# A change to a kernel

A Trainium2 kernel in Tile. Each change is traced through the code before it is run; then its result is given, and at the end why.

## The inputs

From the reference program:

~~~python
kernel_name = 'mk_gnn_preln_d1_gnn_r8_08bc4e'
_drawn_inputs = setup_inputs
def setup_inputs(seed: int=0):
    np.random.seed(seed)
    _w = jnp.asarray
    def _rec_inputs():
        import jax
        import jax.numpy as jnp
        _gk = jax.random.key(seed)
        x = -0.0003713 + 1 * jax.random.normal(jax.random.fold_in(_gk, 1), (12500, 128), jnp.float32)
        _s = jax.random.randint(jax.random.fold_in(_gk, 2), (200000,), 0, 12500, jnp.int32)
        _d = jax.random.randint(jax.random.fold_in(_gk, 3), (200000,), 0, 12500, jnp.int32)
        _loop = jnp.arange(12500, dtype=jnp.int32)
        src = jnp.concatenate([_s, _d, _loop])
        dst = jnp.concatenate([_d, _s, _loop])
        _o = jnp.argsort(dst, stable=True)
        src = src[_o]
        dst = dst[_o]
        edge_attr_48 = -4.21973e-05 + 0.999841 * jax.random.normal(jax.random.fold_in(_gk, 12), (412500, 48), jnp.float32)
        return (x, src, dst, edge_attr_48)
    x, src, dst, edge_attr_48 = _rec_inputs()
    def _L0_gnn_setup():
        import jax, jax.numpy as jnp
        import numpy as np
        N_NODES = 12500
        N_EDGES = 200000
        NODE_DIM = 128
        EDGE_DIM = 48
        GLOBAL_DIM = 64
        N_GRAPHS = 64
        HIDDEN = 256
        key = jax.random.key(seed)
        ks = jax.random.split(key, 9)
        nodes = jax.random.normal(ks[0], (N_NODES, NODE_DIM), dtype=jnp.float32)
        edges = jax.random.normal(ks[1], (N_EDGES, EDGE_DIM), dtype=jnp.float32)
        edge_index = jax.random.randint(ks[2], (2, N_EDGES), 0, N_NODES, dtype=jnp.int64)
        batch = jnp.sort(jax.random.randint(ks[3], (N_NODES,), 0, N_GRAPHS, dtype=jnp.int64))
        graph_globals = jax.random.normal(ks[4], (N_GRAPHS, GLOBAL_DIM), dtype=jnp.float32)
        in_dim = NODE_DIM + EDGE_DIM + GLOBAL_DIM
        s1 = 1.0 / np.sqrt(in_dim)
        s2 = 1.0 / np.sqrt(HIDDEN)
        W1 = jax.random.uniform(ks[5], (in_dim, HIDDEN), minval=-s1, maxval=s1, dtype=jnp.float32)
        b1 = jax.random.uniform(ks[6], (HIDDEN,), minval=-s1, maxval=s1, dtype=jnp.float32)
        W2 = jax.random.uniform(ks[7], (HIDDEN, NODE_DIM), minval=-s2, maxval=s2, dtype=jnp.float32)
        b2 = jax.random.uniform(ks[8], (NODE_DIM,), minval=-s2, maxval=s2, dtype=jnp.float32)
        return {'nodes': nodes, 'edges': edges, 'edge_index': edge_index, 'batch': batch, 'graph_globals': graph_globals, 'W1': W1, 'b1': b1, 'W2': W2, 'b2': b2}
    _L0_gnn_all = _L0_gnn_setup()
    _L0_gnn_in = {k: v for k, v in _L0_gnn_all.items() if k in ('graph_globals', 'W1', 'b1', 'W2', 'b2')}
    del _L0_gnn_all
    return {'x': x, 'src': src, 'dst': dst, 'edge_attr_48': edge_attr_48, 'L0_gnn_graph_globals': _L0_gnn_in['graph_globals'], 'L0_gnn_W1': _L0_gnn_in['W1'], 'L0_gnn_b1': _L0_gnn_in['b1'], 'L0_gnn_W2': _L0_gnn_in['W2'], 'L0_gnn_b2': _L0_gnn_in['b2']}
def setup_inputs(seed=0):
    import zlib
    import numpy as np
    out = dict(_drawn_inputs(seed))
    spreads = {}
    factors = {'L0_gnn_b1': 4.149}
    for name, (base, spread) in spreads.items():
        noise = np.random.default_rng([zlib.crc32(name.encode()), seed]).standard_normal(out[name].shape)
        drawn = base * np.exp(spread * noise) if base else spread * noise
        out[name] = jnp.asarray(drawn.astype(out[name].dtype))
    for name, factor in factors.items():
        out[name] = (out[name] * factor).astype(out[name].dtype)
    return out
~~~

## The kernel

This version passes the check below. Parts that the changes do not touch are left out, as marked.

~~~python
from contextlib import ExitStack
from itertools import groupby
import concourse.bass as bass
import concourse.tile as tile
from concourse import mybir
from concourse.bass import ds
from concourse._compat import with_exitstack
from concourse.masks import make_identity
F32 = mybir.dt.float32
I32 = mybir.dt.int32
AF = mybir.ActivationFunctionType
OP = mybir.AluOpType
# ... lines 13 to 17 left out
T = 6
CE = P * T
CG = 4
GE = CG * CE
GI = 11
IE = GI * GE
IN = 1024
BN = 512
R = 4
ZR = 2
DF = 3
GSTEP = 93
BACK = 46
WIN = 186
V = 28
ROW = 320
LEAD = 24
NV = 32
# ... lines 36 to 42 stand in the diff
    for bank, lo, hi in ((0, 0, BN), (1, BN, 2 * BN), (0, 2 * BN, 3 * BN)):
        s, e = max(a, lo), min(a + WIN, hi)
        if s < e:
            out.append((bank, s - lo, s - a, e - s))
    return out
class Flow:
    def __init__(self, nc, tc):
        self.nc, self.tc = nc, tc
        self.of = {"PE": nc.tensor, "ACT": nc.scalar, "DVE": nc.vector, "POOL": nc.gpsimd, "SP": nc.sync}
        self.seq = []
        self.at = None
    def op(self, eng, name, reads, writes, emit, dma=False, late=None, other=None):
        self.seq.append(dict(eng=eng, name=name, r=tuple(reads), w=tuple(writes), emit=emit, dma=dma, it=self.at, late=late or {}, other=other))
    def chain(self, eng, name, reads, writes, *fns):
        for n, fn in enumerate(fns):
            self.op(eng, f"{name}.{n}", reads, writes, lambda i, fn=fn: [fn()])
    def order(self, loop):
        lo, hi = loop
        writer, readers, count = {}, {}, {}
        domain = lambda o: "D:" + o["name"] if o["dma"] else o["eng"]
        knows = {e: {} for e in self.of}
        self.body, self.ahead = {}, {e: {} for e in self.of}
        self.first = {}
        for n, o in enumerate(self.seq):
# ... lines 67 to 69 left out
            self.first.setdefault(o["name"], o)
        inside = lambda o: o["it"] is not None and lo <= o["it"] <= hi
        aside = {}
        names = {o["name"] for o in self.seq if inside(o)}
        for o in self.seq:
            e = o["eng"]
            if inside(o) and o["name"] in self.skip:
# ... lines 77 to 80 left out
            def learn(d):
                if d["name"] in self.skip and inside(d):
# ... lines 83 to 95 left out
            if inside(o):
                for name, back in self.body.get(o["name"], []):
                    for d in self.at_name(name, o["it"] - back):
                        learn(d)
            for n in sorted(deps, reverse=True):
                d = deps[n]
                if max(known.get(domain(d), -1), known.get("W:" + d["name"], -1)) >= d["n"]:
                    continue
                if domain(d) == e == domain(o) == "PE":
                    continue
                if not inside(o):
                    o["waits"].append(d)
                elif d["name"] in names:
                    self.body.setdefault(o["name"], []).append((d["name"], o["it"] - d["it"]))
                else:
                    self.ahead[e][d["name"]] = max(self.ahead[e].get(d["name"], 0), d["count"])
# ... lines 112 to 120 left out
        waited |= {n for w in self.body.values() for n, _ in w} | {n for w in self.ahead.values() for n in w}
        made, self.sem, self.rank = {}, {}, {}
        for o in self.seq:
            n = o["name"]
            if n not in waited:
                continue
            key = n if n in names or o["dma"] else o["eng"]
            if key not in made:
                made[key] = [self.tc.alloc_semaphore(key.replace(".", "_")), 0]
# ... lines 130 to 133 left out
        self.at_lo = {o["name"]: o["count"] for o in self.seq if o["it"] == lo}
# ... lines 135 to 137 left out
        self.given = {n: k + (n in self.skip) for n, k in self.extra.items()}
    def at_name(self, name, it):
        if not hasattr(self, "index"):
            self.index = {}
        if len(self.index) == 0:
            for o in self.seq:
                self.index.setdefault((o["name"], o["it"]), []).append(o)
        return [o for o in self.index.get((name, it), []) if "knew" in o]
    def unit(self, name):
        return 16 if self.first[name]["dma"] else 1
    def prepare(self, eng):
        for n, k in sorted(self.given.items()):
            if k and self.first[n]["eng"] == eng:
                self.of["ACT" if eng == "PE" else eng].sem_inc(self.sem[n], k * self.unit(n))
    def emit(self, o, waits, i, form=None):
        eng = self.of[o["eng"]]
        late = [(o["late"][n], s, v) for n, s, v in waits if n in o["late"]]
        waits = [(s, v) for n, s, v in waits if n not in o["late"]]
# ... lines 156 to 158 left out
        made = (o["emit"] if form is None else o["other"][form])(i)
        if waits and not alone:
            made[0]._wait_ge(*waits[0])
        for k, s, v in late:
# ... lines 163 to 167 left out
    def straight(self, some):
        for o in some:
            self.emit(o, [(d["name"], self.sem[d["name"]], self.value(d)) for d in o["waits"]], o["it"])
    def run(self):
        lo, hi = self.loop
        nc = self.nc
        start = [o for o in self.seq if o["it"] is None or o["it"] < lo]
        body = [o for o in self.seq if o["it"] == lo]
        end = [o for o in self.seq if o["it"] is not None and o["it"] > hi]
        soon = [o for o in start if o["eng"] == "ACT" and o["dma"] and not o["waits"]]
        self.straight(soon)
        for e in self.of:
            self.prepare(e)
        self.straight([o for o in start if o["eng"] != "PE" and o not in soon])
        regs = {}
        for o in body:
            for n, back in self.body.get(o["name"], []):
                u = self.unit(n)
                key = (o["eng"], u, (self.at_lo[n] - lo - back + self.extra[n]) * u)
                if key not in regs:
                    regs[key] = self.of[o["eng"]].alloc_register(f"w_{o['eng']}_{len(regs)}")
        def zero(e):
            for (f, u, v), r in regs.items():
                if e == f:
                    self.of[e].reg_mov(r, v + lo * u)
        def ahead(e, late=False):
            for n, c in sorted(self.ahead[e].items()):
                if (e == "PE" and n in self.weights) == late:
                    self.of[e].wait_ge(self.sem[n], (self.rank[n, c] + self.extra[n]) * self.unit(n))
        def repeat(o, i, form=None):
            waits = []
            for n, back in self.body.get(o["name"], []):
                u = self.unit(n)
                waits.append((n, self.sem[n], regs[(o["eng"], u, (self.at_lo[n] - lo - back + self.extra[n]) * u)]))
            self.emit(o, waits, i, form)
        def count(e):
            for (f, u, _), r in regs.items():
                if e == f:
                    self.of[e].reg_add(r, r, u)
        others = [e for e in self.of if e != "PE"]
        for e in others:
            zero(e)
            ahead(e)
        until = {o["name"]: o["it"] for o in self.seq if o["it"] is not None and lo <= o["it"] <= hi}
        with nc.Fori(lo, hi + 1, 1, engines=[self.of[e].engine for e in others]) as i:
            for e in others:
                mine = [o for o in body if o["eng"] == e]
                for (until_, other, skip), some in groupby(mine, lambda o: (until[o["name"]], tuple(sorted(o["other"] or {})), o["name"] in self.skip)):
                    some = list(some)
                    with ExitStack() as last:
                        if other or until_ < hi:
                            last.enter_context(self.of[e].If(i < min(other, default=until_ + 1)))
                        if skip:
                            last.enter_context(self.of[e].If(i > lo))
                        for o in some:
                            repeat(o, i)
                    for k in other:
                        with self.of[e].If(i == k):
                            for o in some:
                                repeat(o, i, k)
                count(e)
        own = [o for o in body if o["eng"] == "PE"]
        pe = nc.tensor
        j = pe.alloc_register("turn")
        blocks = {}
        def part(name, over, come=True):
            if come:
                pe.br("pe_" + name)
            blocks[name] = nc.switch_bb("pe_" + name, parent=blocks[over]) if over in blocks else nc.switch_bb("pe_" + name)
            blocks.setdefault(None, blocks[name].parent)
        def either(under, yes, no, turned=None):
            if turned == "IS_GE":
                pe.br_cmp(j, under, "pe_" + no, "pe_" + yes, turned)
# ... lines 241 to 315 stand in the diff
        part("after", "both1", False)
        self.straight(end)
def general(tc, x, dst, edge_attr, graph_globals, W1, b1, W2, b2, out):
    nc = tc.nc
    N, D = x.shape
    E, DE = edge_attr.shape
    G = graph_globals.shape[1]
    H = W1.shape[1]
    NCH = -(-E // CE)
    NFULL = E // CE
    TAIL = E - NFULL * CE
    TP = TAIL // T
    NB = -(-NCH // P)
    NH = H // P
    WA = 64
    with tc.tile_pool(name="any", bufs=1) as ap, tc.tile_pool(name="ps_any", bufs=1, space=PSUM) as pp:
        ident = ap.tile([P, P], F32, name="g_ident")
        make_identity(nc, ident)
# ... lines 334 to 340 left out
        lo_row = ap.tile([1, NB * P], I32, name="g_lo")
        hi_row = ap.tile([1, NB * P], I32, name="g_hi")
# ... lines 343 to 346 left out
        def block(c, rows):
            at = slice(c, c + rows) if isinstance(c, int) else ds(c, rows)
            nc.vector.tensor_copy(df[:rows], di[:rows])
            nc.vector.tensor_reduce(sp[:rows, 0:1], df[:rows], AX.X, OP.min)
            nc.vector.tensor_reduce(sp[:rows, 1:2], df[:rows], AX.X, OP.max)
            nc.vector.tensor_scalar(sp[:rows], sp[:rows], 0.0, float(N - 1), OP.max, OP.min)
            nc.vector.tensor_scalar(df[:rows], df[:rows], sp[:rows, 0:1], None, OP.subtract)
            for s, row in ((0, lo_row), (1, hi_row)):
                pr = pp.tile([1, P], F32, name="g_pr")
                nc.tensor.transpose(pr[:, :rows], sp[:rows, s:s + 1], ident[:rows, :rows])
                nc.vector.tensor_copy(row[:, at], pr[:, :rows])
            for t in range(T):
                pt = pp.tile([P, P], F32, name="g_pt")
                nc.tensor.transpose(pt[:, :rows], dv[:rows, t, :], ident[:rows, :rows])
                nc.scalar.copy(rel[:, at, t], pt[:, :rows])
        with tc.For_i(0, (NB - 1) * P, P) as c:
            nc.sync.dma_start(di, dst[ds(c * CE, P * CE)].rearrange("(c e) -> c e", e=CE))
            block(c, P)
        b = (NB - 1) * P
        full, rows = NFULL - b, NCH - b
        nc.sync.dma_start(di[:full], dst[b * CE:NFULL * CE].rearrange("(c e) -> c e", e=CE))
        if full < rows:
            n = CE // TAIL
            with nc.allow_non_contiguous_dma(reason="one row"):
                nc.sync.dma_start(
                    di[full:rows, :n * TAIL].rearrange("a (n e) -> a n e", e=TAIL),
                    dst[None, None, E - TAIL:E].to_broadcast([1, n, TAIL]))
                nc.sync.dma_start(di[full:rows, n * TAIL:], dst[None, E - TAIL:E - TAIL + CE - n * TAIL])
        block(b, rows)
        def windows(ev, rv, c):
            lo, hi = [nc.values_load(row[0:1, c], min_val=0, max_val=N - 1,
                                     skip_runtime_bounds_check_because="clamped to 0..N-1 on the chip")
# ... lines 379 to 381 left out
            with tc.For_i(lo, hi + 1, WA) as at:
                at = nc.s_assert_within(at, 0, N - 1, skip_runtime_bounds_check_because="at most hi")
# ... lines 384 to 390 left out
                nc.vector.tensor_tensor(aggT[:, ds(at, WA)], aggT[:, ds(at, WA)], ps, OP.add)
# ... lines 392 to 400 left out
        w1h = ap.tile([D, H], F32, name="g_w1h")
        w1a = ap.tile([DE, H], F32, name="g_w1a")
        w1u = ap.tile([G, H], F32, name="g_w1u")
        w2 = ap.tile([P, NH, D], F32, name="g_w2")
        b1_sb = ap.tile([P, NH], F32, name="g_b1")
        u = ap.tile([G, 1], F32, name="g_u")
        b2_sb = ap.tile([P, D], F32, name="g_b2")
        bias = ap.tile([P, NH], F32, name="g_bias")
        nc.sync.dma_start(w1h, W1[0:D])
        nc.sync.dma_start(w1a, W1[D:D + DE])
        nc.sync.dma_start(w1u, W1[D + DE:D + DE + G])
# ... lines 412 to 415 left out
        nc.sync.dma_start(b2_sb, b2[None, :].to_broadcast([P, D]))
# ... lines 417 to 422 left out
        def mlp(a, m):
            xt = ap.tile([P, D], F32, name="g_x")
# ... lines 425 to 434 left out
            xn = ap.tile([P, D], F32, name="g_xn")
            nc.scalar.activation(xn[:m], xt[:m], AF.Relu, bias=sh[:m], scale=sc[:m])
            pt = pp.tile([P, P], F32, name="g_pt")
            nc.tensor.transpose(pt[:, :m], xn[:m], ident[:m, :m])
# ... lines 439 to 444 left out
            for k in range(NH):
                ph = pp.tile([P, P], F32, name="g_ph")
                nc.tensor.matmul(ph[:, :m], w1h[:, k * P:(k + 1) * P], hT[:, :m], start=True, stop=False)
                nc.tensor.matmul(ph[:, :m], w1a[:, k * P:(k + 1) * P], ag[:, :m], start=False, stop=True)
                nc.scalar.activation(hid[:, k, :m], ph[:, :m], AF.Relu, bias=bias[:, k:k + 1])
            po = pp.tile([P, D], F32, name="g_po")
            for k in range(NH):
                nc.tensor.matmul(po[:m], hid[:, k, :m], w2[:, k], start=(k == 0), stop=(k == NH - 1))
            ot = ap.tile([P, D], F32, name="g_ot")
# ... lines 454 to 474 left out
):
    nc = tc.nc
    N, D = x.shape
    E, DE = edge_attr.shape
    G = graph_globals.shape[1]
    H = W1.shape[1]
    NH = H // P
    NIT = E // IE
    NCH = -(-E // CE)
    NFULL = E // CE
# ... lines 485 to 487 left out
    NB = -(-NCH // P)
# ... lines 489 to 498 left out
    const = sbufs.enter_context(tc.tile_pool(name="const", bufs=1))
# ... lines 500 to 502 left out
    S = [bank("s0"), bank("s1")]
    agg = [bank("ax"), bank("ay")]
    pt = bank("pt")
    ph = [bank("ph0"), bank("ph1")]
    po = bank("po")
    lead = const.tile([P, LEAD], F32)
    wide = [const.tile([P, len(p) * CG, ROW], F32, name=f"e{s}") for s, p in enumerate(SLOTS)]
    e = [w[:, :, :T * DE] for w in wide]
# ... lines 511 to 518 left out
    edge = [(j, frm, w, bk, at) for j, g in enumerate(SLOTS[-1]) for bk, at, frm, w in pieces(g)]
# ... lines 520 to 526 left out
    xt = [const.tile([P, r, D], F32, name=f"x{k}") for k, r in two]
    xn = [const.tile([P, r, D], F32, name=f"xn{k}") for k, r in two]
# ... lines 529 to 535 left out
    RD = R * D
    hold = [const.tile([P, (NIT + 2) * RD], F32, name=f"hold{k}") for k in ("a", "b")]
    x0 = [hold[1][:, (8 + k) * RD:(9 + k) * RD].rearrange("p (r d) -> p r d", d=D) for k in range(2)]
    assert (NB + DF) * CE <= NIT * RD
    ssr = const.tile([P, 2, DE], F32)
    w1h = const.tile([D, H], F32)
    w1a = const.tile([P, H], F32)
    w1u = const.tile([G + 1, H], F32)
    w2 = const.tile([P, NH, D], F32)
    u = const.tile([G + 1, 1], F32)
    b2_sb = const.tile([P, D], F32)
    b2_row = const.tile([1, D], F32)
    ones = const.tile([1, P], F32)
    bias = const.tile([P, NH], F32)
    ident = const.tile([P, P], F32)
# ... lines 551 to 562 left out
    di = [spare[:, b * CE:(b + 1) * CE].bitcast(I32) for b in range(NB)]
    df = [spare[:, (NB + k) * CE:(NB + k + 1) * CE] for k in range(DF)]
    fc = [const.tile([P, 1], F32, name=f"fc{k}") for k in range(NB)]
    mf_all = const.tile([P, NB * P // CG], F32)
    mf = [mf_all[:, k * P // CG:(k + 1) * P // CG] for k in range(NB)]
    vv = const.tile([P, NB * P // CG], F32)
# ... lines 569 to 572 left out
    A, B, Z = 0, 1, 2
    def dma(eng, name, reads, writes, dst_ap, src_ap, other=None):
        def emit(i):
            with nc.allow_non_contiguous_dma(reason="small pieces"):
                return [f.of[eng].dma_start(dst_ap(i) if callable(dst_ap) else dst_ap, src_ap(i) if callable(src_ap) else src_ap)]
        op(eng, name, reads, writes, emit, dma=True, other=other)
    def load_dst(b, tail=False):
        rows = min(P, NCH - b * P)
# ... lines 581 to 583 left out
        if not tail:
            dma("SP", f"ld{b}", [], [k], d[:full], dst[b * P * CE:(b * P + full) * CE].rearrange("(c e) -> c e", e=CE))
        elif full < rows:
            n = CE // TAIL
            dma("SP", f"ld{b}r", [], [k + "r"], d[full:rows, :n * TAIL].rearrange("a (n e) -> a n e", e=TAIL),
                dst[None, None, E - TAIL:E].to_broadcast([1, n, TAIL]))
            dma("SP", f"ld{b}s", [], [k + "s"], d[full:rows, n * TAIL:], dst[None, E - TAIL:E - TAIL + CE - n * TAIL])
    def span(ap, i, a, n):
        return ap[ds(a(i), n)] if not isinstance(i, int) else ap[a(i):a(i) + n]
    def load_e(s, j, only=None):
        for k, g in enumerate(SLOTS[s]):
            if only not in (None, k):
                continue
# ... lines 597 to 599 left out
    def load_rest():
        at = (NIT * GI + 1) * GE
        dma("SP", "lez", [], ["e0.0", "e0.1"], e[0][:, :FULL], edge_attr[at:at + FULL * CE].rearrange("(c p t) d -> p c (t d)", p=P, t=T))
# ... lines 603 to 605 left out
    def load_x(k, n, eng="ACT"):
        rest = lambda i: [f.of[eng].dma_start(xt[A][:, :ZR].rearrange("p r d -> p (r d)"), x[N - P * ZR:].rearrange("(p r) d -> p (r d)", r=ZR))]
        none = lambda i: [f.of[eng].nop(nofuse=True)]
        dma(eng, f"lx{k}", [], [f"x{k}"], xt[k].rearrange("p r d -> p (r d)"),
            lambda i: rows_of(x, i, lambda i: (i + n) % NIT * IN + k * BN, P, R), other={NIT - n: rest if k == A else none})
    def store(name, k, j, eng="SP"):
        dma(eng, name, [f"hold{k}.{j}"], [], rows_of(out, j, lambda j: j * IN + k * BN, P, R), hold[k][:, (j + 1) * RD:(j + 2) * RD])
    def store_z():
        q = Z0 + RP - RP % 16
        for tag, lo, hi, eng in (("", Z0, q, "SP"), ("t", q, P, "ACT")):
            dma(eng, "soz" + tag, [f"hold{A}.{NIT}"], [], out[N - (P - lo) * ZR:N - (P - hi) * ZR].rearrange("(p r) d -> p (r d)", r=ZR),
                hold[A][lo:hi, (NIT + 1) * RD:(NIT + 1) * RD + ZR * D])
    flat = base.rearrange("p i g -> p (i g)")
    def dst_shape(b):
        rows = min(P, NCH - b * P)
        return rows, min(P // CG, NG - b * P // CG), b * P // CG
    def dst_1(b):
        rows, n, g0 = dst_shape(b)
        d = di[b]
        k = f"di{b}"
        src = [k] + ([k + "r", k + "s"] if b == NB - 1 else [])
        op("DVE", f"fc{b}", src, [f"fc{b}"], lambda i: [nc.vector.tensor_copy(fc[b][:rows], d[:rows, 0:1])])
        k = b % DF
        op("DVE", f"df{b}", src + [f"fc{b}"], [f"df{k}"], lambda i: [
            nc.vector.tensor_scalar(df[k][:rows], d[:rows], fc[b][:rows], (V - 1) / 2, OP.subtract, OP.subtract)])
        op("DVE", f"mf{b}", [f"fc{b}", "m4", "mfz"], [f"mf{b}"], lambda i: [nc.vector.tensor_scalar(mf[b][:rows], m4[:rows], fc[b][:rows], None, OP.mult)])
    def dst_2(b):
        rows, n, g0 = dst_shape(b)
        dv = df[b % DF].rearrange("c (p t) -> c t p", t=T)
        rv = rel[:, :, b * P:b * P + rows]
        for t0 in range(0, T, 3):
            key, bk = (("PT", pt), ("PH0", ph[0]), ("PO", po))[(2 * b + t0 // 3) % 3]
            pv = bk[:, :3 * P].rearrange("p (t c) -> p t c", t=3)
            op("PE", f"td{b}.{t0}", [f"df{b % DF}", "ident"], [key],
               lambda i, t0=t0, pv=pv: [nc.tensor.transpose(pv[:, t, :rows], dv[:rows, t0 + t, :], ident[:rows, :rows]) for t in range(3)])
            op("ACT", f"cd{b}.{t0}", [key], [f"rel{b}.{t0}"], lambda i, t0=t0, pv=pv: [nc.scalar.copy(rv[:, t0:t0 + 3], pv[:, :, :rows])])
    def middles():
        op("PE", "of", [f"mf{b}" for b in range(NB)] + ["aq"], ["of"], lambda i: [
            nc.tensor.matmul(agg[0][:, :NG], aq.rearrange("c k n -> c (k n)"), mf_all[:, :NG], start=True, stop=True, skip_group_check=True)])
    def dst_3(key, some):
        g0 = some[0] * (P // CG)
        n = min(NG, (some[-1] + 1) * (P // CG)) - g0
        vs = [f"vv{b}" for b in some]
        op("DVE", f"vv{some[0]}", [key, "base"], vs, lambda i: [
            nc.vector.tensor_tensor(vv[:, g0:g0 + n], agg[0][:, g0:g0 + n], flat[:, g0:g0 + n], OP.subtract)])
        op("DVE", f"of{some[0]}x", vs + ["nmod"], [f"off{b}" for b in some], lambda i: [
            nc.vector.tensor_scalar(off[:, g0:g0 + n], vv[:, g0:g0 + n], nmod, (WIN - V) / 2, OP.add, OP.add)])
    def farthest():
        op("DVE", "fa", [f"rel{b}.{t0}" for b in range(NB) for t0 in (0, 3)], ["far"], lambda i: [nc.vector.tensor_reduce(
            far, rel[:, :, :NCH], AX.XY, OP.max, apply_absolute_value=True)])
    def verdict_0():
        v0 = NG - 1
        live = NV * (NCH - v0 * CG)
        vs = [f"vv{b}" for b in range(NB)]
        op("DVE", "w0", vs, ["worst1"], lambda i: [nc.vector.tensor_reduce(worst[:, 0:1], vv[:, :v0], AX.X, OP.max, apply_absolute_value=True)])
        op("DVE", "w1", vs, ["worst2"], lambda i: [nc.vector.tensor_reduce(worst[:live, 1:2], vv[:live, v0:NG], AX.X, OP.max, apply_absolute_value=True)])
# ... lines 662 to 669 left out
    def verdict_2():
        op("PE", "wt", ["wcol", "ident"], ["S1"], lambda i: [nc.tensor.transpose(S[1][:1, :P], wcol, ident)])
# ... lines 672 to 676 left out
    def fetch(j):
        it = (f.at or 0) + j
        g0, g1 = it * GI + 1, min(NG, (it + 1) * GI + 1)
        m = GI * CG
        blocks = [b for b in range(NB) if b * P < g1 * CG and (b + 1) * P > g0 * CG]
        rv = rel_i.rearrange("p g (c t) -> p (g c) t", t=T)
        at = lambda i: ((i + j) * GI + 1) * CG
        op("DVE", "fr", ["relz"] + [f"rel{b}.{t0}" for b in blocks for t0 in (0, 3)], ["rel_i"], lambda i: [nc.vector.tensor_scalar(
            rv, (rel[:, :, at(i):at(i) + m] if isinstance(i, int) else rel[:, :, ds(at(i), m)]).rearrange("p t c -> p c t"),
            0.0, None, OP.add)])
    def fetch_off(j):
        it = (f.at or 0) + j
        g0, g1 = it * GI + 1, min(NG, (it + 1) * GI + 1)
        blocks = [b for b in range(NB) if b * P < g1 * CG and (b + 1) * P > g0 * CG]
        op("DVE", "fo", ["offz"] + [f"off{b}" for b in blocks], ["off_i"], lambda i: [nc.vector.tensor_scalar(
            off_i, cols(off, i, lambda i: (i + j) * GI + 1, GI), 0.0, None, OP.add)])
    def onehot(name, o, reads, r):
        k, n = r.shape[1], r.shape[2]
        ov = o.rearrange("p (k n) v -> p k n v", k=k)
        op("DVE", f"oh{name}", reads + ["iota_v"], [f"oh{name}"], lambda i: [nc.vector.tensor_tensor(
            ov, iota_v[:, None, None, :].to_broadcast([P, k, n, V]), r[:, :, :, None].to_broadcast([P, k, n, V]), OP.is_equal)])
# ... lines 698 to 703 left out
    def split(name, o, some, reads, value):
        emits, c = [], 0
        for j, frm, w, _, _ in some:
# ... lines 707 to 714 left out
    def place_ends(sides):
        todo = []
        for side in sides:
            sv, pv, some = ((ss[5], pln, near), (ssf, plf, far_))[side]
            c = 0
            for j, frm, w, bk, at in some:
                todo.append((-w, side, sv[:, j], pv[:, c:c + w], bk, at, w))
                c += w
        todo.sort(key=lambda v: (v[0], 1 - v[1]))
        fresh = sides == (1,)
        op("PE", "pc5" + "f" * fresh, [v for side in sides for v in (("ss5", "pln"), ("ssf", "plf"))[side]],
           [f"bk{b}" for b in sorted({v[4] for v in todo})], lambda i: [
            nc.tensor.matmul(agg[bk][HI * bk:HI * bk + DE, at:at + w], sv, pv, start=fresh and n == 0, stop=True, skip_group_check=True)
            for n, (_, _, sv, pv, bk, at, w) in enumerate(todo)], late={"ss5": 1} if 0 in sides else None)
# ... lines 729 to 732 left out
    def add_up(name, k, o, ev, sv, reads, n):
        m = -(-n // CG)
        todo = [(j, t, c) for j in range(m) for t in range(T) for c in range(min(CG, n - j * CG))]
        op("PE", f"su{name}", [f"oh{name}"] + reads, [f"S{k}"], lambda i: [
            nc.tensor.matmul(
                S[k][NV * c:NV * c + V, j * DE:(j + 1) * DE], o[:, (j * CG + c) * T + t], ev[:, j * CG + c, t * DE:(t + 1) * DE],
                start=(t == 0), stop=(t == T - 1), skip_group_check=True)
            for j, t, c in todo], late={f"le{name}.1": CG * T})
# ... lines 741 to 744 left out
    def place(s, fresh=(), part=None):
        groups, sv, pv = SLOTS[s], ss[s], pl[s]
        todo = [(n, j) + v for j, g in enumerate(groups) for n, v in enumerate(pieces(g)) if part is None or v[0] == part]
        todo.sort(key=lambda v: v[2] if len(groups) == 1 else (v[0] if v[1] == 0 else 1 - v[0], v[1]))
        seen = set()
        def emit(i):
            seen.clear()
            out = []
            for _, j, bk, at, frm, w in todo:
                h = HI * bk
                out.append(nc.tensor.matmul(agg[bk][h:h + DE, at:at + w], sv[:, j], pv[:, j, frm:frm + w],
                                            start=bk in fresh and bk not in seen, stop=True, skip_group_check=True))
                seen.add(bk)
            return out
        op("PE", f"pc{s}" + ("" if part is None else f".{part}"), [f"ss{s}", f"pl{s}"], [f"bk{b}" for b in sorted({v[2] for v in todo})], emit)
    def stats(k, front=""):
        src, key = (x0[k], f"xf{k}") if front == "f" else (xt[k], f"x{k}")
        op("DVE", f"st{front}{k}", [key], [f"st{k}"], lambda i: [nc.vector.bn_stats(st[:, k * R + r], src[:, r]) for r in range(R)])
    def variance(front=""):
        s, v = sm, st
        op("DVE", f"sm0{front}", [f"st{k}" for k in (A, B)], ["sma"], lambda i: [
            nc.vector.tensor_tensor(s[:, 0:2], v[:, :, 1:3].rearrange("p r c -> p c r"), v[:, :, 4:6].rearrange("p r c -> p c r"), OP.add)])
        op("DVE", f"sm1{front}", [f"st{k}" for k in (A, B)], ["smb"], lambda i: [
            nc.vector.tensor_tensor(s[:, 2], v[:, :, 1], v[:, :, 4], OP.subtract)])
        f.chain("DVE", f"sm2{front}", ["sma"], ["smb"],
            lambda: nc.vector.tensor_tensor(s[:, 2], s[:, 2], s[:, 2], OP.mult),
            lambda: nc.vector.scalar_tensor_tensor(s[:, 3], s[:, 2], D / 4.0, s[:, 1], OP.mult, OP.add))
    def root(front=""):
        op("ACT", f"sq{front}", ["smb", "eps"], ["sc"], lambda i: [nc.scalar.activation(sc, sm[:, 3], AF.Sqrt, bias=eps, scale=1.0 / D)])
# ... lines 774 to 777 left out
    def norm(k, front="", some=range(R)):
        c = k * R
        src, key = (x0[k], f"xf{k}") if front == "f" else (xt[k], f"x{k}")
        for r in some:
# ... lines 782 to 785 left out
    def add_b(k, n, front="", eng="DVE"):
        src, key = (x0[k], f"xf{k}") if front == "f" else (xt[k], f"x{k}")
        op(eng, f"xb{k}", [key, "b2"] + (["spare"] if k == A and f.at + n > 0 else []), [f"hold{k}.{f.at + n}"], lambda i: [
            f.of[eng].tensor_tensor(held(k, i, n), src, b2_sb[:, None, :].to_broadcast([P, R, D]), OP.add)])
    def turn(k, bk, key, n=R):
        pv = bk.rearrange("p (r c) -> p r c", r=R)
        op("PE", f"tu{k}", [f"xn{k}", "ident"], [key], lambda i: [nc.tensor.transpose(pv[:, r], xn[k][:, r], ident) for r in range(n)])
        op("ACT", f"hT{k}", [key], [f"hT{k}"], lambda i: [nc.scalar.copy(hT[k][:, :n], pv[:, :n])])
# ... lines 794 to 798 left out
    def layer_x(name, key, o, k, a, first=True):
        src = hT[A][:, :ZR, Z0:] if k == Z else hT[k]
        op("PE", f"hh{name}", [f"hT{k % 2}", "w1h"], [key], lambda i: [
            nc.tensor.matmul(o, w1h[:, a * P:(a + 1) * P], src, start=first, stop=False, skip_group_check=True)])
    def layer_e(name, key, o, k, a):
        h = HI * (k % 2)
        op("PE", f"ha{name}", [f"ag{k}", "w1a", "w1b"], [key], lambda i: [
            nc.tensor.matmul(o, w1a[h:h + DE, a * P:(a + 1) * P], ag[k // 2][h:h + DE], start=False, stop=True, skip_group_check=True)])
# ... lines 807 to 810 left out
    middle = [(a, k) + v for a, bs in ((1, (("PT", pt), ("PO", po))), (0, (("PH0", ph[0]), ("PH1", ph[1])))) for k, v in enumerate(bs)]
# ... lines 812 to 814 left out
    def second(k, bk, key, j):
        ov = bk.rearrange("p (r d) -> p r d", r=R)
        op("PE", f"w2{k}", [f"hid{k}.{a}" for a in range(NH)] + ["w2"], [key], lambda i: [
            nc.tensor.matmul(ov[:, r], hid[k][:, a, r], w2[:, a], start=(a == 0), stop=(a == NH - 1)) for r in range(R) for a in range(NH)])
        op("DVE", f"ho{k}", [key] + (["spare"] if k == A else []), [f"hold{k}.{f.at + j}"], lambda i: [
            nc.vector.tensor_tensor(held(k, i, j), ov, held(k, i, j), OP.add)])
    def last_b():
        n = R // 2
        for h, eng, key, bk in ((0, "SP", "PH1", ph[1]), (1, "ACT", "PO", po)):
            ov = bk.rearrange("p (r d) -> p r d", r=R)
            some = slice(h * n, (h + 1) * n)
            op("PE", f"w2{B}.{h}", [f"hid{B}.{a}" for a in range(NH)] + ["w2"], [key], lambda i, h=h, ov=ov: [
                nc.tensor.matmul(ov[:, r], hid[B][:, a, r], w2[:, a], start=(a == 0), stop=(a == NH - 1))
                for r in range(h * n, (h + 1) * n) for a in range(NH)])
            rows = held(B, NIT, -1)[:, some]
            op("DVE", f"ho{B}.{h}", [key, f"hold{B}.{NIT - 1}"], [f"hold{B}.{NIT - 1}.{h}"], lambda i, rows=rows, some=some, ov=ov: [
                nc.vector.tensor_tensor(rows, ov[:, some], rows, OP.add)])
            dma(eng, f"sob{h}", [f"hold{B}.{NIT - 1}.{h}"], [],
                rows_of(out, NIT - 1, lambda j: j * IN + BN, P, R).rearrange("p (r d) -> p r d", r=R)[:, some], rows)
    def second_z(bk, key):
        for r in range(ZR):
            op("PE", f"w2{Z}.{r}", [f"hid{Z}.{a}" for a in range(NH)] + ["w2"], [key], lambda i, r=r: [
                nc.tensor.matmul(bk[:, r * D:(r + 1) * D], hid[Z][:, a, r], w2[:, a], start=(a == 0), stop=(a == NH - 1))
# ... lines 838 to 846 stand in the diff
            load_dst(b)
        load_dst(NB - 1, True)
        dma("SP", "lb2", [], ["b2r"], b2_row, b2[None, :])
        dma("SP", "le5.1", [], ["e5.1"], e[5][:, CG:], edge_attr[:GE].rearrange("(c p t) d -> p c (t d)", p=P, t=T))
        load_e(0, 1, 0)
        load_e(0, 1, 1)
        load_e(1, 1)
        load_x_next(2, "SP")
        dma("SP", "lw1h", [], ["w1h"], w1h, W1[0:D])
        dma("SP", "lw1a", [], ["w1a"], w1a[0:DE], W1[D:D + DE])
        dma("SP", "lw1b", [], ["w1b"], w1a[HI:HI + DE], W1[D:D + DE])
        dma("SP", "lw2", [], ["w2"], w2, W2.rearrange("(a p) d -> p a d", p=P))
        for s in range(2, NS):
            for k in (0, 1):
                if (s, k) != (5, 1) and k < len(SLOTS[s]):
                    load_e(s, 1, k)
        pool = lambda name, w, fn, r=(): op("POOL", name, r, w, lambda i: [fn()])
        pool("id0", ["ident"], lambda: nc.gpsimd.memset(ident, 0.0))
        pool("id1", ["ident"], lambda: nc.gpsimd.affine_select(
            out=ident, in_=ident, compare_op=OP.not_equal, fill=1.0, base=0, pattern=[[-1, P]], channel_multiplier=1), ["ident"])
# ... lines 867 to 876 left out
        op("DVE", "c0", [], ["eps", "zero", "worst1", "worst2"], lambda i: [
            nc.vector.memset(zero, 0.0), nc.vector.memset(eps, EPS), nc.vector.memset(worst, 0.0)])
        op("DVE", "u1", [], ["u1"], lambda i: [nc.vector.memset(u[G:], 1.0), nc.vector.memset(ones, 1.0)])
        op("DVE", "sz", [], ["bk1", "S0", "S1"], lambda i: [
            nc.vector.memset(v, 0.0) for v in (agg[1][:, :DE], S[0][:, :2 * DE], S[1][:, :2 * DE])])
        op("ACT", "c1", ["eps"], ["sc"], lambda i: [nc.scalar.activation(sc[:, 0:1], eps, AF.Sqrt, bias=eps)])
        for k in (A, B):
            dma("ACT", f"lxf{k}", [], [f"xf{k}"], x0[k].rearrange("p r d -> p (r d)"), rows_of(x, 0, lambda i, k=k: k * BN, P, R))
        f.chain("DVE", "nm", [], ["nmod_i", "nmod"],
            lambda: nc.vector.tensor_scalar(nmod_i, nmod_i, NV - 1, None, OP.bitwise_and),
            lambda: nc.vector.tensor_copy(nmod, nmod_i),
            lambda: nc.vector.tensor_scalar(nofar, nmod, float(V), 4096.0, OP.is_ge, OP.mult),
            lambda: nc.vector.tensor_tensor(nmod, nmod, nofar, OP.add))
        op("DVE", "m4", ["ident"], ["m4"], lambda i: [nc.vector.tensor_reduce(m4, ident.rearrange("c (g k) -> c g k", k=CG), AX.X, OP.add)])
        f.chain("DVE", "aq", ["ident"], ["a4", "aq"],
            lambda: nc.vector.tensor_reduce(a4, ident.rearrange("c (g k) -> c k g", k=CG), AX.X, OP.add),
            lambda: nc.vector.tensor_copy(aq, a4[:, :, None].to_broadcast([P, CG, NV])))
        op("DVE", "c3", ["iota_v"], ["iota_v"], lambda i: [nc.vector.tensor_scalar(iota_v, iota_v, 0.5, None, OP.mult)])
# ... lines 895 to 900 stand in the diff
        dma("POOL", "lw1u", [f"fc{NB - 1}"], ["w1u"], w1u[:G], W1[D + DE:D + DE + G])
        dma("POOL", "lu", [f"fc{NB - 1}"], ["u"], u[:G], graph_globals[0:1].rearrange("a g -> g a"))
        dma("POOL", "lb1", [f"fc{NB - 1}"], ["b1"], w1u[G:], b1[None, :])
        stats(B, "f")
        variance("f")
        root("f")
        onehot(5, oh[5][:, q:], ["rel0.0", "rel0.3"], rel[:, :, :CG].rearrange("p t c -> p c t"))
        fetch(1)
        onehots(0)
        onehots(1)
        shift("f")
        op("PE", "su5", ["oh5", "e5.1"], ["bk1"], lambda i: [
            nc.tensor.matmul(agg[1][NV * c:NV * c + V, :DE], oh[5][:, (CG + c) * T + t], e[5][:, CG + c, t * DE:(t + 1) * DE],
# ... lines 914 to 927 stand in the diff
        stats(A, "g")
        stats(B, "g")
        variance("g")
        root("g")
        op("ACT", "ssf", ["bk1", "sc"], ["ssf", "bk1"], lambda i: [nc.scalar.copy(ssf[:, 1], agg[1][:, :DE])])
        dst_3("of", range(NB))
        op("DVE", "bj", ["of"], ["bias"], lambda i: [nc.vector.tensor_scalar(bias, agg[0][:, NG:NG + NH], 0.0, None, OP.add)])
        op("DVE", "spare", [], ["spare", "bk0"] + [f"di{b}" for b in range(NB)] + [f"di{NB - 1}r", f"di{NB - 1}s"] + [f"df{k}" for k in range(DF)],
           lambda i: [nc.vector.memset(spare[:, 0:1], 0.0)])
        op("DVE", "oi", ["off0"], ["off_i"], lambda i: [nc.vector.tensor_copy(off_i[:, GI - 2:], off[:, 0:1].to_broadcast([P, 2]))])
        shift("g")
        for s in (3, 4, 5):
            onehots(s)
    def load_x_next(n, eng="ACT"):
        for k in (A, B):
            load_x(k, n, eng)
    def body(it):
        f.at = it
        def add_slots(*some):
            for s in some:
                sums(s)
                if it < NIT - 1:
                    load_e(s, 1)
        more = it < NIT - 1
        add_slots(0, 1)
        fetch(1)
        onehots(0)
        places_far()
        fetch_off(0)
        places(0)
        places(1)
        stats(A)
        stats(B)
        variance()
        layers(layer_e)
        layers(relu)
        add_slots(2, 3)
        turn(A, pt, "PT")
        turn(B, po, "PO")
        root()
        shift()
        second(A, ph[0], "PH0", -1)
        places(2)
        places(3)
        second(B, ph[1], "PH1", -1)
        places(4)
        places_near()
        add_b(A, 1)
        add_b(B, 1)
        norm(A)
# ... lines 978 to 995 left out
        sums_out(A)
        sums_out(B)
    def epilogue():
        f.at = NIT
# ... lines 1000 to 1002 left out
        for j in range(NIT - 1):
            for k in (A, B):
                store("soh", k, j)
        rest = lambda j, c: P if j * CG + c < FULL else TP
        op("PE", "sur", ["oh0", "oh1", "e0.0", "e0.1", "ezt"], ["S1"], lambda i: [
            nc.tensor.matmul(S[1][NV * c:NV * c + V, j * DE:(j + 1) * DE], oh[j][:rest(j, c), c * T + t], e[0][:rest(j, c), j * CG + c, t * DE:(t + 1) * DE],
                             start=(t == 0), stop=(t == T - 1), skip_group_check=True)
# ... lines 1010 to 1015 left out
        turn(A, S[0], "S0", ZR)
        layers(layer_e)
        place_ends((1,))
        todo = [(j,) + v for j, g in enumerate((1, 2)) for v in pieces(g)]
        op("PE", "pcr", ["ssr", "pl0", "pl1"], ["bk0"], lambda i: [
            nc.tensor.matmul(agg[bk][:DE, at:at + w], ssr[:, j], pl[j][:, 0, frm:frm + w], start=False, stop=True, skip_group_check=True)
            for j, bk, at, frm, w in todo])
# ... lines 1023 to 1027 left out
        for a in range(NH):
            layer_e(f"z{a}", "S0", zr[a], Z, a)
        for a in range(NH):
            relu(f"z{a}", "S0", zr[a], Z, a)
        second(A, ph[0], "PH0", -1)
        store("soa", A, NIT - 1)
        verdict_2()
        second_z(pt, "PT")
        store_z()
        last_b()
        for e_ in f.of:
            op(e_, f"rb{e_}", ["bad"], [], lambda i, e_=e_: [f.of[e_].reg_load(flag_of[f.of[e_].engine], bad[0:1, 0:1])])
    flags = nc.alloc_registers("bad")
    flag_of = {r.engine: r for r in flags}
    prologue()
    for it in range(NIT):
        body(it)
    epilogue()
# ... lines 1046 to 1052 stand in the diff
    f.order((0, NIT - 1))
    tc.mark_branch_hint_location("skip", engines=[ET.PE, ET.DVE])
    with tc.tile_critical(no_gpsimd_drain=True):
        f.run()
    isbad = nc.snap(flags, min_val=0, max_val=1)
    sbufs.close()
    with tc.If(isbad >= 1, label="skip"):
        general(tc, x, dst, edge_attr, graph_globals, W1, b1, W2, b2, out)
_INS = ["x", "dst", "edge_attr_48", "L0_gnn_graph_globals", "L0_gnn_W1", "L0_gnn_b1", "L0_gnn_W2", "L0_gnn_b2"]
_OUTS = [((12500, 128), "float32")]
def kernel(**inputs):
    import numpy as _np
    import concourse.bacc as _bacc
    import concourse.tile as _tile
    from concourse import mybir as _mybir
    from concourse.bass_utils import run_bass_kernel_spmd as _run
    nc = _bacc.Bacc("TRN2", target_bir_lowering=False, num_devices=1)
    arrays, args = {}, []
    for name in _INS:
        a = _np.ascontiguousarray(inputs[name])
        arrays[f"in_{name}_dram"] = a
        args.append(nc.dram_tensor(f"in_{name}_dram", a.shape, _mybir.dt.from_np(a.dtype), kind="ExternalInput").ap())
    for i, (shape, dtype) in enumerate(_OUTS):
        dt = _mybir.dt.from_np(_np.dtype(dtype))
        args.append(nc.dram_tensor(f"out_{i}_dram", shape, dt, kind="ExternalOutput").ap())
# ... lines 1078 to 1082 left out
~~~

## The check

Each version is built for the chip and then run in the instruction-level simulator with its race detector on. The run must end, and the outputs must be finite and agree with the reference within bounds. A version can fail by a data race, a semaphore race, a deadlock, NaN or inf, wrong values, a read of memory that it has not written, or a refusal by the build. The simulator fills memory that was never written with NaN and refuses most reads of bytes that still belong to an earlier tile. Tile gives a tile its slot at its first write; tiles of one tag take their slots in the order in which the code first writes them, while other ready work may be reordered; a deadlock over slots is found when the kernel is built.

## Change 1, to the kernel above

~~~diff
--- before.py
+++ after.py
@@ -36,7 +36,7 @@
 SLOTS = [(1, 6), (2, 7), (3, 8), (5,), (4, 9), (10, 11)]
 NS = len(SLOTS)
 HI = 64
-WARM = 2, 2
+WARM = 1, 3, 1
 def pieces(g):
     a = GSTEP * g - BACK if g < GI else IN - BACK
     out = []
@@ -241,75 +241,58 @@
             else:
                 pe.br_cmp(j, under, "pe_" + yes, "pe_" + no, turned or "IS_LT")
         todo = [o for o in start if o["eng"] == "PE"]
-        a, b = ([o["name"] for o in todo].index(v) for v in self.cuts)
-        def work(n, over, some):
-            part(f"work{n}", over, False)
-            self.straight(some)
-            if n == 2:
+        cut = [0] + [[o["name"] for o in todo].index(v) for v in self.cuts] + [len(todo)]
+        def work(k, over, under, to, other):
+            part(f"work{k}", over, False)
+            pe.reg_mov(j, k + 1)
+            self.straight(todo[cut[k]:cut[k + 1]])
+            if k == 2:
                 ahead("PE")
-            pe.br("pe_gate")
+            either(under, to, other, "IS_GE")
+        own_ = [list(some) for _, some in groupby(own, lambda o: o["name"] in self.skip)]
+        def turn(k):
+            for o in own_[k]:
+                repeat(o, None)
         n = 5
         turns = hi - lo + 1
         pe.reg_mov(j, 0)
         zero("PE")
         part("head", None)
+        either(1, "touch", "work0", "IS_GE")
+        work(0, "head", 2, "brief0", "work1")
+        work(1, "head", 4, "if1", "work2")
+        work(2, "head", 4, "first", "touch")
+        part("touch", "head", False)
+        either(1, "work0", "first")
+        part("first", "head", False)
+        turn(0)
+        part("if0", "first")
+        either(n, "brief0", "whole0")
+        part("whole0", "if0", False)
+        turn(1)
+        pe.br("pe_both0")
+        part("brief0", "head", False)
+        either(2, "work1", "brief0a")
+        part("brief0a", "brief0", False)
+        self.straight(todo[cut[3]:])
         pe.reg_add(j, j, 1)
-        either(2, "early3", "late")
-        part("late", "head", False)
-        either(n, "early", "gate", "IS_GE")
-        part("early", "late", False)
-        either(2, "work0", "early1", "IS_EQ")
-        work(0, "early", todo[:a])
-        part("early1", "early", False)
-        either(3, "work1", "early2", "IS_EQ")
-        work(1, "early1", todo[a:b])
-        part("early2", "early1", False)
-        either(4, "work2", "early3", "IS_EQ")
-        work(2, "early2", todo[b:])
-        part("early3", "head", False)
-        either(2, "head", "early4")
-        part("early4", "early3", False)
-        pe.br("pe_gate")
-        part("gate", "head", False)
-        either(n, "if0", "first", "IS_GE")
-        part("first", "gate", False)
-        at, k = "first", 0
-        for skip, some in groupby(own, lambda o: o["name"] in self.skip):
-            some = list(some)
-            if not skip:
-                for o in some:
-                    repeat(o, None)
-                continue
-            part(f"if{k}", at if k else "gate")
-            at = f"if{k}"
-            if k == 0:
-                either(n + 1, "brief0", "whole0", "IS_GE")
-                part("whole0", at, False)
-                for o in some:
-                    repeat(o, None)
-                pe.br("pe_both0")
-                part("brief0", at, False)
-                either(3, "head", "brief0a")
-                part("brief0a", "brief0", False)
-                either(n, "if1", "both0", "IS_GE")
-                part("both0", at, False)
-            else:
-                either(n + 1, "brief1", "whole1")
-                part("brief1", at, False)
-                either(4, "head", "brief1a")
-                part("brief1a", "brief1", False)
-                either(n, "tail", "brief1b")
-                part("brief1b", "brief1a", False)
-                ahead("PE", True)
-                pe.br("pe_tail")
-                part("whole1", at, False)
-                for o in some:
-                    repeat(o, None)
-                part("tail", at)
-                either(n, "head", "both1")
-                part("both1", "tail", False)
-            at = f"both{k}" if k else "if0"
-            k += 1
+        either(n, "tail", "both0", "IS_GE")
+        part("both0", "head", False)
+        turn(2)
+        part("if1", "head")
+        either(4, "work2", "if1a")
+        part("if1a", "if1", False)
+        either(n, "brief1", "whole1", "IS_GE")
+        part("brief1", "if1a", False)
+        pe.reg_add(j, j, 1)
+        ahead("PE", True)
+        pe.br("pe_tail")
+        part("whole1", "if1a", False)
+        turn(3)
+        part("tail", "head")
+        either(n, "both0", "both1")
+        part("both1", "tail", False)
+        turn(4)
         count("PE")
         pe.reg_add(j, j, 1)
         either(n + turns, "first", "after")
@@ -838,9 +821,10 @@
                 for a in range(NH)])
         rows = hold[A][:, (NIT + 1) * RD:(NIT + 1) * RD + ZR * D]
         op("DVE", f"ho{Z}", [key], [f"hold{A}.{NIT}"], lambda i: [nc.vector.tensor_tensor(rows, bk[:, :ZR * D], rows, OP.add)])
-    def warm(n):
-        op("PE", "warm", ["ident", f"xf{A}"], ["PH1"], lambda i: [
-            nc.tensor.matmul(ph[1], ident, x0[A].rearrange("p r d -> p (r d)"), start=True, stop=True, skip_group_check=True) for _ in range(n)])
+    def warm(n, tag="", wide=True):
+        rows = x0[A].rearrange("p r d -> p (r d)") if wide else ident
+        op("PE", "warm" + tag, ["ident"] + [f"xf{A}"] * wide, ["PH1"], lambda i: [
+            nc.tensor.matmul(ph[1][:, :rows.shape[1]], ident, rows, start=True, stop=True, skip_group_check=True) for _ in range(n)])
     def prologue():
         f.at = -1
         for b in range(NB):
@@ -895,6 +879,8 @@
         for b in range(NB):
             dst_1(b)
             dst_2(b)
+            if 0 < b < NB - 1:
+                warm(WARM[0], "n", False)
             if b == 2:
                 stats(A, "f")
         middles()
@@ -914,14 +900,14 @@
                              start=(t == 0), stop=(t == T - 1), skip_group_check=True)
             for t in range(T) for c in range(CG)])
         load_e(5, 1, 1)
-        warm(WARM[0])
+        warm(WARM[1])
+        op("PE", "b2b", ["b2r", "u1"], ["PH1"], lambda i: [nc.tensor.matmul(ph[1][:, :D], ones, b2_row, start=True, stop=True, skip_group_check=True)])
         op("PE", "bi", ["w1u", "u", "u1", "b1"], ["of"], lambda i: [
             nc.tensor.matmul(agg[0][:, NG + a:NG + a + 1], w1u[:, a * P:(a + 1) * P], u, start=True, stop=True, skip_group_check=True) for a in range(NH)])
-        op("PE", "b2b", ["b2r", "u1"], ["PH1"], lambda i: [nc.tensor.matmul(ph[1][:, :D], ones, b2_row, start=True, stop=True, skip_group_check=True)])
         norm(A, "f")
         op("ACT", "b2c", ["PH1"], ["b2"], lambda i: [nc.scalar.copy(b2_sb, ph[1][:, :D])])
         norm(B, "f")
-        warm(WARM[1])
+        warm(WARM[2], "z")
         add_b(A, 1, "f", "POOL")
         add_b(B, 1, "f", "POOL")
         onehots(2)
@@ -1046,7 +1032,7 @@
     f.at = NIT + 1
     ends = [f"x{k}" for k in (A, B)] + [f"hold{B}.{NIT - 1}.{h}" for h in range(2)] + [f"hold{k}.{j}" for k in (A, B) for j in range(NIT + 1)]
     op("SP", "end", [], ends, lambda i: [nc.sync.nop(nofuse=True)])
-    f.cuts = "td1.0", "of"
+    f.cuts = "td1.0", "of", "warmz"
     f.skip = {f"{n}{k}.{a}" for n in ("ha", "hi") for k in (A, B) for a in range(NH)} | {f"{n}{k}" for n in ("w2", "ho", "st") for k in (A, B)} | {
         "sm0", "sm1", "sm2.0", "sm2.1", "sq", "sh.0", "sh.1"}
     f.weights = ("lw1h", "lw1a", "lw1b", "lw2")
~~~

### Trace

1. Hunks.
- `WARM` becomes 1, 3, 1.
- PE control flow in `run`: three cuts, four pieces of `todo`, new blocks, register `j` set by `reg_mov`, `own_` groups emitted by `turn(k)`, `ahead("PE")` at the end of `work2`, `todo[cut[3]:]` after it.
- `warm` gains `tag` and `wide`; the narrow form writes `ph[1][:, :128]` from `ident`.
- Prologue: `warmn` after `dst_2(b)` for 0<b<NB-1.
- `warm(WARM[1])`; `b2b` moved before `bi`; last warm named `warmz`.
- `f.cuts` gains "warmz".

2. Sense of `either`. With "IS_GE" it emits `br_cmp(j, under, no, yes, IS_GE)`, so j<under goes to `yes`. The default IS_LT also sends j<under to `yes`. Both forms mean the same.

3. Start path, n=5.
- head: j=0, j<1 → touch. touch: j<1 → work0.
- work0: j=1, runs `todo[0:cut1]`, 1<2 → brief0. brief0: 1<2 → work1.
- work1: j=2, 2<4 → if1. if1: 2<4 → work2.
- work2: j=3, runs "of" up to `warmz`, then `ahead("PE")`, 3<4 → first.
- first: `turn(0)` (trip lo), branch to if0; 3<5 → brief0; 3≥2 → brief0a.
- brief0a: runs `todo[cut[3]:]`, j=4, 4<5 → tail. tail: 4<5 → both0.
- both0: `turn(2)`, branch to if1; 4≥4 → if1a; 4<5 → brief1.
- brief1: j=5, `ahead("PE", True)`, tail; 5≥5 → both1: `turn(4)`, `count`, j=6, first.
The first trip runs groups 0, 2, 4 and skips 1 and 3, as the old flow did.

4. Later trips. NIT = 412500 // (11·4·768 = 33792) = 12, taking P=128, so turns = 12. With j=6: first, whole0 (`turn(1)`), both0, if1a, whole1 (`turn(3)`), tail, both1. The trip entered with j=16 ends with j=17, and 17<17 fails → after. That gives j=6..16, 11 full trips plus the brief one, 12 in all. In the old flow j=5 was the brief trip and the end test was the same line, so the counts agree.

5. Are there five groups in `own_`? PE ops in `body`: sums (not skipped), `ha` (skipped), sums and `tu`, `w2A`/`w2B` (skipped), the rest. `places(2)` and `places(3)` sit between the two `second` calls, and the names `pl0`, `pl1` are read by the PE placing matmuls, with the body of `places` left out. The old loop named only `if0` and `if1`, and a third skipped group would have reused `brief1`. Two skipped groups, with `both1` closing on unskipped work, fit indices 0 to 4.

6. The new ordering: `todo[cut[3]:]` is now emitted after `turn(0)` of trip lo, whereas `Flow.order` derived its waits from `seq`, where those ops come before the loop. What is in that piece? `warmz`, and any PE op after it in the prologue. The printed remainder is `add_b` on POOL, `onehots`, `stats`, `variance`, `root`, `ssf` on ACT, `dst_3`, `bj`, `spare`, `oi`, `shift`. `dst_3` is DVE only, and `onehot` is DVE. So the piece is `warmz` alone, one matmul into the whole of `ph[1]`.

7. What does `warmz` wait on? It writes "PH1" after `b2c` (ACT) read it, so it waits for `b2c`. `ident` and `xf0` are known from the earlier `warm`. Could that wait deadlock when moved later? `b2c` reads what `b2b` writes, which runs in work2, and the ACT ops before it need no PE op after work2, so it completes regardless.

8. Does `turn(0)` rely on knowledge gained by `warmz`? `order` records that PE knows ACT up to `b2c` once `warmz` has passed. Group 0 is `sums(0)`, `sums(1)`: writes to S0/S1, reads of `oh`, `e`. ACT compute ops up to `b2c` are `c1`, `cd*`, `root("f")`, `norm(A,"f")`, `b2c`; none touches S. Knowledge carried through `b2c` from DVE: S was zeroed by `sz`, which also writes "bk1", and `su5` writes "bk1" in work2, so PE is already ordered after `sz` there. `onehots(0)`, `onehots(1)` are emitted before `shift("f")`, which `norm(A,"f")` presumably follows, so `b2c` could carry them. But `oh0` and `oh1` are names inside the loop (`onehots(0)` in `body`), so dependences on them go to `self.body` with `back` = 0 − (−1) = 1, and later trips need that same wait on the previous trip's one-hot. The body waits are shared by all trips, so the wait exists on trip lo as well, by `repeat`. The lines of `learn` and the gathering of `deps` are left out. Loads `le0`, `le1` are DMA domains no ACT op knows. This suspicion closes on the body waits.

9. Does anyone wait on `warmz`'s semaphore count? Prologue PE ops that are waited for share the key "PE", apart from `su5`, a name that the loop has too. No op waits for `warmz`, so it gets no semaphore (`if n not in waited: continue`), and loop ops have their own keys (`key = n if n in names`). The next writer of "PH1" in the loop is PE, skipped by the PE==PE rule; on the executed path `warmz` comes before `turn(2)` and after `turn(0)`, which does not touch ph[1]. On trip lo `hi` and `ho`, the readers of PH1, are skipped. The Trainium skill, "TensorE: Matmul & The Clock Gate", states that matmuls start and end in program order, so later PH1 writes land after `warmz`.

10. Does `ahead("PE")` before `warmz` deadlock? It waits on prologue ops outside the loop names. Such an op would have to depend on `warmz`. After `warmz` no prologue op lists "PH1"; `add_b` reads `xf0`, as `warmz` does, and two reads make no edge. `spare` writes `di`, `df`, `bk0`, none used by `warmz`. No cycle forms. `x0[A]` lies in `hold[1]` at slot 8, first overwritten by `xbB` many trips later, long after.

11. `warmn`. NCH = ceil(412500/768) = 538, NB = 5, so it is emitted for b = 1, 2, 3, three ops of one name. It reads `ident` (known since `td0`) and writes `ph[1][:, :128]`, fp32 128×128, legal in one bank. `dst_2` uses pt, ph0 and po only, so no other engine is on ph[1]. Nobody outside PE depends on `warmn`, so the repeated name needs no semaphore. `[f"xf{A}"] * wide` with False yields an empty list.

12. `b2b` before `bi`. `b2b` writes ph[1] after three `warm` matmuls, in PE order; `b2c` waits on `b2b`. `bi` writes `agg[0][:, NG+a]`, a different bank from the one `b2c` reads, so no collision arises. `bi` reads `u1` and declares it. Its `start=True` clears bits, not data, so the output of "of" stays, as before. Readers of key "of" (`dst_3`, `bj`) follow `bi`, which is in work2.

13. Block names. Each branch target has one `part`: head, touch, work0–2, first, if0, whole0, brief0, brief0a, both0, if1, if1a, brief1, whole1, tail, both1, after. Each block but the last, `after`, ends in a branch, either explicit or by `part` with `come=True`. Parents named exist by the time of use; `part("after", "both1", False)` finds `both1`. The cut names "td1.0", "of", "warmz" are all PE ops in `start`.

14. Weighing. No certain fault was found. The riskiest access is `turn(0)` running ahead of `warmz`, closed by the `self.body` waits that `repeat` applies on every trip and by `su5` being ordered after `sz`. A residual risk lies in the left-out knowledge logic. The version is expected to pass.

Verdict before the run: it passes the check (chance of passing: 77 in 100).

### Result

The version failed with a data race.

~~~text
RaceCondition: Single-core race (core 0)
READ(oh0_86) without proper synchronization with prior op WRITE(oh0_86) which is DVE instruction #46, but this READ is only synchronized with DVE instructions through #44.
Prior Instruction I-288 : DVE TensorTensor wait:S[fr]>=1 out=[dt.float32@oh0_86_set:[[1344, 128], [1, 1344]]] in=[dt.float32@iota_v_134_set:[[28, 128], [0, 2], [0, 24], [1, 28]], dt.float32@rel_i_84_set:[[264, 128], [120, 2], [1, 24], [0, 28]]] op=AluOpType.is_equal 
Current Instruction I-580 :  PE Matmult wait:S[le0_0]>=R[PE_w_PE_0] out=[dt.float32@s0_65_set:[[512, 28], [1, 48]]] in=[dt.float32@e0_74_set:[[2560, 128], [1, 48]], dt.float32@oh0_86_set:[[1344, 128], [1, 28]]] start_tensor_calc=True stop_tensor_calc=False tile_size=(128, 32) tile_position=(0, 0) 
~~~

## Trying a fix

Step 8 raised this hazard and closed it wrongly. The message has PE ordered through DVE #44 only; `oh0_86` is DVE #46, and the matmul waits on `le0_0` alone. `order` skips a known dependence, so `repeat` likely adds no `oh0` wait. That knowledge came with `warmz`'s wait on `b2c`, which now follows `turn(0)`. One repair is to pass those waits before `first`, covering `oh0` and `oh1`.

~~~diff
--- before.py
+++ after.py
@@ -248,4 +248,7 @@
             self.straight(todo[cut[k]:cut[k + 1]])
             if k == 2:
+                for o in todo[cut[3]:]:
+                    for d in o["waits"]:
+                        pe.wait_ge(self.sem[d["name"]], self.value(d))
                 ahead("PE")
             either(under, to, other, "IS_GE")
~~~

`work2` now ends with every wait that `order` gave the moved piece, so group 0 starts with the knowledge `order` assumed, while `warmz` itself stays behind `turn(0)`. `b2c` needs `b2b`, emitted earlier in `work2`, so the early wait should not deadlock. `warmz` repeats its wait harmlessly. The remaining risks are the left-out `value` and a second fault in the new blocks that the race hid; both look small. Chance of passing: 86 in 100.

The patched version passed the check.

The pass confirms that the waits taken over from `warmz`, made before `first`, order group 0; the patched version was not run on a chip. It cures the race with more order than needed: `turn(0)` now also waits for `b2c`, so the overlap that the change opened between group 0 and `norm(A, "f")` and `b2c` is given up. A wait for the `oh0` and `oh1` writes alone, in `work2`, would be narrower; it was not tried, and whether it covers all that group 0 needs rests on lines left out.

## Why change 1 failed

A dependence is left without a wait when `max(known.get(domain(d), -1), ...) >= d["n"]` holds in `seq` order, so the wait that gave this knowledge has to run before the ops that rest on it. Before the change the last warm ran in `work2`, ahead of the loop, and its wait stood for the missing one. The lines of `learn`, `norm` and `shift`, through which `b2c` would carry the knowledge of the one-hots, are left out; that `warmz`'s waits cover the one-hots is borne out by the patched run, which adds only those waits.

The Trainium skill, "Trainium Architecture — The Big Picture", says engines synchronize only through semaphores, so a chip could read unwritten one-hots too, depending on timing (not run).

The trace in hindsight. Step 8 named the path ("so `b2c` could carry them") and then closed it with "This suspicion closes on the body waits." It assumed that every dependence on a loop name reaches `self.body`. The printed loop in `order` tests `known` and does `continue` before the `self.body.setdefault(...)` branch, so a dependence known on every trip is never recorded. On later trips PE likely has the knowledge from waiting on DVE ops traced after `onehots(0)`, such as the `pl{s}` tiles that `place` reads. The trace did not test that case.

Step 14 repeated the false closure. Its point about `su5` and `sz` covers the zeroing by `sz`, not `oh0`. The block walk in steps 3 and 4 (12 trips) and the content of the moved piece in step 6 hold on recount.

To carry over. When a kernel computes its own waits from a traced order and drops those an engine already knows, any op emitted later than its traced position must be checked: list what its wait taught the engine, and confirm that each op now running ahead of it that needs that knowledge still gets it, from a wait of its own or from another wait that comes before it.
